# A change to a kernel

A Trainium2 kernel in raw Bass. Each change is traced through the code before it is run; then its result is given, and at the end why.

## The inputs

From the reference program:

~~~python
kernel_name = 'mk_flamingo_gated_d2_seqx_r8_975eb1'
~~~

The reference program's inputs, by name, type and shape:

~~~text
x: float32 [8, 128, 128]
ctx_1024: float32 [8, 128, 128]
g_xattn: float32 [2]
g_ffn: float32 [2]
L0_xattn_w_q: float32 [128, 128]
L0_xattn_b_q: float32 [128]
L0_xattn_w_k: float32 [128, 128]
L0_xattn_b_k: float32 [128]
L0_xattn_w_v: float32 [128, 128]
L0_xattn_b_v: float32 [128]
L0_xattn_w_o: float32 [128, 128]
L0_xattn_b_o: float32 [128]
L0_ffn_w_gate: float32 [512, 128]
L0_ffn_w_up: float32 [512, 128]
L0_ffn_w_down: float32 [128, 512]
L1_xattn_Wq: float32 [128, 128]
L1_xattn_bq: float32 [128]
L1_xattn_Wk: float32 [128, 128]
L1_xattn_bk: float32 [128]
L1_xattn_Wv: float32 [128, 128]
L1_xattn_bv: float32 [128]
L1_xattn_Wo: float32 [128, 128]
L1_xattn_bo: float32 [128]
L1_ffn_Wg: float32 [16, 128]
L1_ffn_We_gate: float32 [16, 64, 128]
L1_ffn_We_up: float32 [16, 64, 128]
L1_ffn_We_down: float32 [16, 128, 64]
L1_ffn_Ws_gate: float32 [256, 128]
L1_ffn_Ws_up: float32 [256, 128]
L1_ffn_Ws_down: float32 [128, 256]
L1_ffn_Wsg: float32 [1, 128]
~~~

## The kernel

This version passes the check below. Parts that the changes do not touch are left out, as marked.

~~~python
from contextlib import ExitStack
import numpy as np
import concourse.bass as bass
from concourse import mybir
F32 = mybir.dt.float32
BF16 = mybir.dt.bfloat16
ALU = mybir.AluOpType
ACT = mybir.ActivationFunctionType
AX = mybir.AxisListType
B, S, D = 8, 128, 128
H, DK = 16, 8
NB = 4
HG = H // NB
INNER = 512
KEYS = 8
HALF = 4
NE, HID, SHARED = 16, 64, 256
NR = NE + 1
NC = (NE * HID + SHARED) // 128
SCALE = float(DK) ** -0.5
EPS = 1e-5
QMIN = 1e-5
MAGIC = 1.5 * 2.0 ** 23
MASKED = -1e30
A_WQ, A_WK, A_ID = 0, 128, 256
A_BQ, A_BK, A_GX, A_GF, A_MK, A_FM = 384, 385, 386, 388, 390, 394
A_1 = 398
A_WV, A_WO, A_BO, A_BV = (A_1 + 128 * k for k in range(4))
A_COLS = A_1 + 512
L_WQ, L_WK, L_WV, L_WO, L_SEES, L_BO, L_BQ = (128 * k for k in range(7))
L_BK, L_BV = 896, 897
L_COLS = 898
def build(nc, x, ctxT, aw, fw, lw, sel, ew, out):
    es = ExitStack()
    with es:
        def sb(name, shape, dt=F32):
            return es.enter_context(nc.sbuf_tensor(name, shape, dt))
        def sem(name):
            return es.enter_context(nc.semaphore(name))
        bank = [es.enter_context(nc.psum_tensor(f"bank{i}", [128, 512], F32)) for i in range(8)]
        x_all = sb("x_all", [128, B * D])
        cT = sb("cT", [128, B * S])
        a = sb("a", [128, A_COLS])
        ones_sq = sb("ones_sq", [128, 128])
        maskb = sb("maskb", [128, 128], BF16)
        identb = sb("identb", [128, 128], BF16)
        fws = sb("fws", [128, 3 * INNER])
        lws = sb("lws", [128, L_COLS])
        sels = sb("sels", [128, NC * 128], BF16)
        ews = sb("ews", [128, NC * 3 * 128 + NR])
        tg = sb("tg", [128, 4])
        stats = sb("stats", [128, B * 6])
        mv = sb("mv", [128, B * 2])
# ... lines 54 to 59 left out
        W = HALF * 128
# ... lines 61 to 64 left out
        qT = sb("qT", [128, B * S])
# ... lines 66 to 69 left out
        qm = sb("qm", [128, B, HG, S])
        mxs = sb("mxs", [128, 2, 2, 32], BF16)
        mT = sb("mT", [128, S], BF16)
# ... lines 73 to 78 left out
        rl = sb("rl", [128, S])
        oT = sb("oT", [128, S])
        fabs = sb("fabs", [128, 3])
        fmean = sb("fmean", [128, 3])
# ... lines 83 to 85 left out
        fq32 = sb("fq32", [128, 3 * INNER])
# ... lines 87 to 121 left out
        whi = sb("whi", [128, B, 3, NR], BF16)
        wr1 = sb("wr1", [128, B, NR])
        wT = sb("wT", [128, B * S], BF16)
        e_sil = full[:, 0:2, :]
        e_t = xnT
        e_h = rest1[:, 0:2, :]
        names = """ld_x0 ld_x1 ld_c0 ld_c1 ld_a1 ld_a2 ld_f ld_l ld_s ld_e stored ident_ok const_ok gates_ok v_ok vz_zero ob_zero ob_ok minus_ok wT_zero
            ln_stats0 ln_stats1 ln_mv0 ln_mv1 ln_ve0 ln_ve1 ln_rstd0 ln_rstd1
            a_xn proj proj_out km_ok qm_ok
            gbo_ok gbo3_ok x_bo x_bo3 a_S a_mx a_hi a_mid a_mT a_mTs a_T a_exp a_sel a_PV a_rl a_on a_y a_res
            w_abs w_sum w_mean w_clip w_scale w_deq w_r32 w_clipd w_q
            f_xn0 f_xn1 f_xstep f_deqr f_xqr f_xqTp f_xqTs f_gp f_up f_silr f_hr f_hstep f_htr
            f_hTp f_hTs f_yp f_res
# ... lines 135 to 137 left out
        sm = {n: sem(n) for n in names}
        block = es.enter_context(nc.Block())
        def values_of(b):
            flat = vz[:, b, :, :, :].rearrange("p j v e -> p (j v e)")
            return bass.AP(flat.tensor, flat.offset,
                           [list(flat.ap[0]), [HG * 32 + DK, NB], [32, HG], [1, DK]])
        J_K, J_X, J_Q, J_V = (0, 4), (1, 5), (2, 6), (3, 7)
        J_RAW, J_KQ, J_VO = 8, 10, 12
        def group_max(p):
            return bank[2 * p][:, 0:2 * HG].rearrange("p (g v) -> p g v", g=2)
        def job_bank(m):
            if m >= J_KQ:
                return bank[0 if m % 2 else 5]
            return bank[4 + m % 2]
        def tok(t, n, w=128):
            return t[:, bass.ts(n, w)]
        def down_bank(n):
            return bank[6 if n >= HALF else 6 + n % 2]
        def spread_of(k):
            return (NC - 1) * (k // NC) + min(k % NC, NC - 2)
        XSTEPS = 4
        STEPS2 = 4
        @block.sync
        def _(sp):
            sp.dma_start(x_all[:, 0:W], x[:, 0:W]).then_inc(sm["ld_x0"], 16)
            sp.dma_start(a[:, 0:A_1], aw[:, 0:A_1]).then_inc(sm["ld_a1"], 16)
            sp.dma_start(x_all[:, W:2 * W], x[:, W:2 * W]).then_inc(sm["ld_x1"], 16)
            sp.dma_start(fws[:, :], fw).then_inc(sm["ld_f"], 16)
            sp.wait_ge(sm["ld_f"], 16)
            sp.dma_start(ews[:, :], ew).then_inc(sm["ld_e"], 16)
            for done, (first, last) in enumerate(((0, W), (W, W + W // 2), (W + W // 2, 2 * W))):
                sp.wait_ge(sm["e_res"], done + 1)
                sp.dma_start(out[:, first:last], x_all[:, first:last]).then_inc(sm["stored"], 16)
            sp.wait_ge(sm["stored"], 48)
        @block.gpsimd
        def _(pool):
            nc.gpsimd.memset(identb[:, :], 0.0).then_inc(sm["ident_ok"], 1)
            nc.gpsimd.memset(maskb[:, :], 0.0).then_inc(sm["ident_ok"], 1)
            pool.wait_ge(sm["ident_ok"], 2)
# ... lines 177 to 205 left out
            def spread_values(s):
                pool.wait_ge(sm["ld_a2"], 16)
                pool.wait_ge(sm["vz_zero"], 1)
                pool.wait_ge(sm["proj_out"], J_V[s] + 1)
                for b in range(HALF * s, HALF * (s + 1)):
                    nc.gpsimd.tensor_tensor(values_of(b),
                                            vraw[:, b * D:(b + 1) * D].rearrange("p (j v d) -> p j v d", j=NB, v=HG),
                                            a[:, A_BV:A_BV + D].rearrange("p (j v d) -> p j v d", j=NB, v=HG),
                                            ALU.add).then_inc(sm["v_ok"], 1)
            def bias_into_x0(s):
                pool.wait_ge(sm["gbo_ok"], 1)
                pool.wait_ge(sm["a_xn"], 2)
                xs = x_all[:, s * W:(s + 1) * W].rearrange("p (b d) -> p b d", d=D)
                nc.gpsimd.tensor_tensor(xs, xs, gbo[:, :].unsqueeze(1).to_broadcast([128, HALF, D]),
                                        ALU.add).then_inc(sm["x_bo"], 1)
            def causal(n, j):
                pool.wait_ge(sm["a_exp"], 4 * n + j + 1)
                probs = pT[:, j, :].rearrange("p (v q) -> p v q", v=HG)
                nc.gpsimd.affine_select(out=probs, in_=probs, compare_op=ALU.is_ge, fill=0.0, base=0,
                                        pattern=[[0, HG], [1, S]], channel_multiplier=-1).then_inc(sm["a_sel"], 1)
            def own_tokens(w, s):
                product, done = ((kb, "k3s"), (vb, "v3s"))[w]
                pool.wait_ge(sm["ld_l"], 16)
                pool.wait_ge(sm["proj_out"], J_RAW + w + 1)
                seen = raw3[:, w, :, s * HALF * KEYS:(s + 1) * HALF * KEYS].rearrange("p i t -> p t i")
                nc.gpsimd.tensor_tensor(product[:, s, :].rearrange("p (t c i) -> p t c i", c=HALF, i=HALF),
                                        seen.unsqueeze(2).to_broadcast([128, HALF * KEYS, HALF, HALF]),
                                        lws[:, L_SEES:L_SEES + H].rearrange("p (c i) -> p c i", c=HALF).unsqueeze(1)
                                        .to_broadcast([128, HALF * KEYS, HALF, HALF]),
                                        ALU.mult).then_inc(sm[done], 1)
            spread_values(0)
            for n in range(B):
                causal(n, 0)
                causal(n, 1)
                if n == 0:
                    bias_into_x0(0)
                elif n == 3:
                    own_tokens(0, 0)
                elif n == 4:
                    own_tokens(1, 0)
                causal(n, 2)
                causal(n, 3)
                if n == 1:
                    spread_values(1)
                elif n == 2:
                    bias_into_x0(1)
                elif n == 3:
                    own_tokens(0, 1)
                elif n == 4:
                    own_tokens(1, 1)
                elif n == 5:
                    rstd_of(1, 0)
            nc.gpsimd.memset(wT[:, :], 0.0).then_inc(sm["wT_zero"], 1)
            rstd_of(1, 1)
            pool.wait_ge(sm["ln_rstd1"], 2)
# ... lines 261 to 265 left out
            def bias_into_x(s):
                pool.wait_ge(sm["n3r"], s + 1)
                xs = x_all[:, s * W:(s + 1) * W].rearrange("p (b d) -> p b d", d=D)
                nc.gpsimd.tensor_tensor(xs, xs, gbo3[:, :].unsqueeze(1).to_broadcast([128, HALF, D]),
                                        ALU.add).then_inc(sm["x_bo3"], 1)
            for s in range(2):
                rstd_of(2, s)
# ... lines 273 to 275 left out
        def _(act):
# ... lines 277 to 283 left out
            def proj_ready(m):
                act.wait_ge(sm["proj"], m + 1)
            def k_copy(s):
                proj_ready(J_K[s])
                nc.scalar.activation(kT[:, s * W:(s + 1) * W], job_bank(J_K[s])[:, :], ACT.Identity,
                                     bias=a[:, A_BK:A_BK + 1]).then_inc(sm["proj_out"], 1)
            def q_copy(s):
                proj_ready(J_Q[s])
                nc.scalar.activation(qT[:, s * W:(s + 1) * W], job_bank(J_Q[s])[:, :], ACT.Identity,
                                     bias=a[:, A_BQ:A_BQ + 1]).then_inc(sm["proj_out"], 1)
            def v_copy(s):
                proj_ready(J_V[s])
                nc.scalar.activation(vraw[:, s * W:(s + 1) * W], job_bank(J_V[s])[:, :],
                                     ACT.Copy).then_inc(sm["proj_out"], 1)
            def xT_copy(s):
                proj_ready(J_X[s])
                nc.scalar.activation(xnT[:, s, :], job_bank(J_X[s])[:, :], ACT.Copy).then_inc(sm["proj_out"], 1)
            def layer1_copy(w):
                proj_ready(J_RAW + w)
                act.wait_ge(sm["ld_l"], 16)
                nc.scalar.activation(raw3[:, w, :, :].rearrange("p i t -> p (i t)"),
                                     job_bank(J_RAW + w)[:, 0:HALF * B * KEYS], ACT.Identity,
                                     bias=lws[:, (L_BK, L_BV)[w]:(L_BK, L_BV)[w] + 1])\
                    .then_inc(sm["proj_out"], 1)
            def kq_copy(s):
                proj_ready(J_KQ + s)
                nc.scalar.activation(kq[:, s, :], job_bank(J_KQ + s)[:, :], ACT.Copy).then_inc(sm["proj_out"], 1)
            def vo_copy(s):
                proj_ready(J_VO + s)
                nc.scalar.activation(vo[:, s, :], job_bank(J_VO + s)[:, :], ACT.Copy).then_inc(sm["proj_out"], 1)
            def half1_masked(v):
                act.wait_ge(sm["proj_out"], J_K[1] + 1)
                nc.scalar.activation(km[:, HALF:B, v, :], kT[:, W:2 * W].rearrange("p (b t) -> p b t", b=HALF),
                                     ACT.Copy, scale=a[:, A_MK + v:A_MK + v + 1]).then_inc(sm["km_ok"], 1)
            def weights_scaled(m):
                act.wait_ge(sm["w_scale"], 1)
                act.wait_ge(sm["const_ok"], 6)
                nc.scalar.activation(fq32[:, bass.ts(m, INNER)], fws[:, bass.ts(m, INNER)], ACT.Identity,
                                     scale=fscale[:, m:m + 1], bias=magic[:, 0:1]).then_inc(sm["w_r32"], 1)
            def weights_out(m):
                act.wait_ge(sm["w_clipd"], m + 1)
                nc.scalar.activation(fq[:, m, :], fq32[:, bass.ts(m, INNER)], ACT.Identity,
                                     bias=magic[:, 1:2]).then_inc(sm["w_q"], 1)
            def max_copy(n, p):
                act.wait_ge(sm["a_mT"], 2 * n + p + 1)
                if n:
                    act.wait_ge(sm["a_T"], 4 * (n - 1) + 2 * p + 2)
                rows = slice(64 * p, 64 * p + 64)
                nc.scalar.activation(mT[rows, :], bank[6 + n % 2][rows, 3 * S:4 * S], ACT.Copy)\
                    .then_inc(sm["a_mTs"], 1)
            def exp(n, j):
                act.wait_ge(sm["a_T"], 4 * n + j + 1)
                if n:
                    act.wait_ge(sm["a_PV"], 4 * (n - 1) + j + 1)
                nc.scalar.activation(pT[:, j, :], bank[j][:, :], ACT.Exp, scale=SCALE).then_inc(sm["a_exp"], 1)
            k_copy(0)
            xT_copy(0)
            q_copy(0)
            v_copy(0)
            max_copy(0, 0)
            act.wait_ge(sm["gates_ok"], 1)
            act.wait_ge(sm["ld_a2"], 16)
            nc.scalar.activation(gbo[:, :], a[:, A_BO:A_BO + D], ACT.Copy, scale=tg[:, 0:1]).then_inc(sm["gbo_ok"], 1)
            act.wait_ge(sm["ld_l"], 16)
            nc.scalar.activation(gbo3[:, :], lws[:, L_BO:L_BO + D], ACT.Copy,
                                 scale=tg[:, 1:2]).then_inc(sm["gbo3_ok"], 1)
            for n in range(B):
                if n:
                    exp(n - 1, 2)
                    exp(n - 1, 3)
                    max_copy(n, 0)
                if n == 1:
                    q_copy(1)
                elif n == 2:
                    layer1_copy(0)
                    half1_masked(1)
                elif n == 3:
                    half1_masked(3)
                elif n == 4:
                    weights_scaled(0)
                elif n == 5:
                    weights_scaled(2)
                elif n == 6:
                    weights_out(0)
                elif n == 7:
                    weights_out(2)
                exp(n, 0)
                exp(n, 1)
                max_copy(n, 1)
                if n == 0:
                    k_copy(1)
                    xT_copy(1)
                elif n == 1:
                    v_copy(1)
                    half1_masked(0)
                elif n == 2:
                    layer1_copy(1)
                    half1_masked(2)
                elif n == 4:
                    weights_scaled(1)
                elif n == 6:
                    weights_out(1)
            exp(B - 1, 2)
            exp(B - 1, 3)
            nc.scalar.activation(table[:, 0:1], tg[:, 0:1], ACT.Silu)
            def xqT_copy(s):
                act.wait_ge(sm["f_xqTp"], s + 1)
                nc.scalar.activation(f_xqT[:, s * W:(s + 1) * W], bank[4 * (1 - s)][:, :].bitcast(BF16)[:, 0:W],
                                     ACT.Copy).then_inc(sm["f_xqTs"], 1)
            def silu(n):
                u = n % 2
                act.wait_ge(sm["f_gp"], n + 1)
                nc.scalar.activation(f_sil[:, u, :], bank[1 + u][:, :], ACT.Silu,
                                     scale=f_deq[:, 0, bass.ds(n, 1)]).then_inc(sm["f_silr"], 1)
            def hidden_scale(n):
                u = n % 2
# ... lines 400 to 404 left out
            def hT_copy(n):
                u = n % 2
                act.wait_ge(sm["f_hTp"], n + 1)
                nc.scalar.activation(f_hqT[:, u, :], bank[5][:, :], ACT.Identity,
                                     bias=magic[:, 1:2]).then_inc(sm["f_hTs"], 1)
            def xT3_copy(s):
                act.wait_ge(sm["t3p"], s + 1)
                nc.scalar.activation(nT3[:, s, :], bank[7 - s][:, :], ACT.Copy).then_inc(sm["t3s"], 1)
            def exp3(s):
                act.wait_ge(sm["s3r"], s + 1)
                nc.scalar.activation(p3[:, s, :], s3[:, s, :], ACT.Exp, scale=SCALE).then_inc(sm["p3r"], 1)
            def pT3_copy(s):
                act.wait_ge(sm["pt3p"], s + 1)
                nc.scalar.activation(pT3[:, s, :], bank[7][:, :], ACT.Copy).then_inc(sm["pt3s"], 1)
            def xT4_copy(s):
                act.wait_ge(sm["t4p"], s + 1)
                nc.scalar.activation(nT4[:, s, :], bank[5 + 2 * s][:, :], ACT.Copy).then_inc(sm["t4s"], 1)
            def logits_copy(s):
                act.wait_ge(sm["lgp"], s + 1)
                nc.scalar.activation(lg[:, s * HALF:(s + 1) * HALF, :],
                                     bank[5 + 2 * s][:, 0:HALF * NR].rearrange("p (b e) -> p b e", e=NR),
                                     ACT.Copy).then_inc(sm["lgs"], 1)
            def shared_tanh(s):
                act.wait_ge(sm["lgs"], s + 1)
                nc.scalar.activation(th[:, s * HALF:(s + 1) * HALF, NE:NR], lg[:, s * HALF:(s + 1) * HALF, NE:NR],
                                     ACT.Tanh, scale=0.5).then_inc(sm["r_th"], 1)
            def chosen_tanh(s):
                act.wait_ge(sm["r_le"], s + 1)
                nc.scalar.activation(th[:, s * HALF:(s + 1) * HALF, 0:NE], le[:, s * HALF:(s + 1) * HALF, :],
                                     ACT.Tanh, scale=0.5).then_inc(sm["r_th"], 1)
            def wT_copy(s):
                act.wait_ge(sm["wTp"], s + 1)
                act.wait_ge(sm["wT_zero"], 1)
                nc.scalar.activation(wT[0:3 * NR, s * W:(s + 1) * W], bank[5 + 2 * s][:, :].bitcast(BF16)[0:3 * NR, 0:W],
                                     ACT.Copy).then_inc(sm["wTs"], 1)
# ... lines 440 to 499 left out
                    chosen_tanh(1)
                elif k == 9:
                    wT_copy(1)
        @block.vector
        def _(dve):
            V = nc.vector
            def aggregate(r, s):
                dve.wait_ge(sm[f"ln_stats{s}"], HALF * (r + 1))
                for b in range(s * HALF, (s + 1) * HALF):
                    V.bn_aggr(mv[:, 2 * b:2 * b + 2], stats[:, 6 * b:6 * b + 6]).then_inc(sm[f"ln_mv{s}"], 1)
            def wait_rstd(r, s):
                dve.wait_ge(sm[f"ln_mv{s}"], HALF * (r + 1))
                dve.wait_ge(sm[f"ln_rstd{s}"], r + 1)
            def normalize(dst, n):
                return V.tensor_scalar(dst, tok(x_all, n), mv[:, bass.ds(2 * n, 1)], rstd[:, bass.ds(n, 1)],
                                       ALU.subtract, ALU.mult)
            for s in range(2):
                dve.wait_ge(sm[f"ld_x{s}"], 16)
                for b in range(s * HALF, (s + 1) * HALF):
                    V.bn_stats(stats[:, 6 * b:6 * b + 6], x_all[:, b * D:(b + 1) * D]).then_inc(sm[f"ln_stats{s}"], 1)
                aggregate(0, s)
            def normalize_half(s):
                wait_rstd(0, s)
                for b in range(HALF):
                    last = normalize(xn[:, s, b * D:(b + 1) * D], HALF * s + b)
                last.then_inc(sm["a_xn"], 1)
            def k_masked(s):
                dve.wait_ge(sm["proj_out"], J_K[s] + 1)
                dve.wait_ge(sm["ld_a1"], 16)
                for v in range(HG):
                    V.tensor_scalar(km[:, HALF * s:HALF * (s + 1), v, :],
                                    kT[:, s * W:(s + 1) * W].rearrange("p (b t) -> p b t", b=HALF),
                                    a[:, A_MK + v:A_MK + v + 1], None, ALU.mult).then_inc(sm["km_ok"], 1)
            def q_masked(s, v):
                dve.wait_ge(sm["proj_out"], J_Q[s] + 1)
                V.tensor_scalar(qm[:, HALF * s:HALF * (s + 1), v, :],
                                qT[:, s * W:(s + 1) * W].rearrange("p (b t) -> p b t", b=HALF),
                                a[:, A_MK + v:A_MK + v + 1], None, ALU.mult).then_inc(sm["qm_ok"], 1)
            normalize_half(0)
            k_masked(0)
            normalize_half(1)
            dve.wait_ge(sm["ld_f"], 16)
            V.tensor_reduce(fabs[:, :], fws[:, :].rearrange("p (m n) -> p m n", m=3), AX.X, ALU.add,
                            apply_absolute_value=True).then_inc(sm["w_abs"], 1)
            for v in range(HG):
                q_masked(0, v)
            def weights_clipped(m):
                dve.wait_ge(sm["w_r32"], m + 1)
                V.tensor_scalar(fq32[:, bass.ts(m, INNER)], fq32[:, bass.ts(m, INNER)], MAGIC + 1.0, MAGIC - 1.0,
                                ALU.min, ALU.max).then_inc(sm["w_clipd"], 1)
            def weight_scales():
                dve.wait_ge(sm["w_sum"], 1)
                V.tensor_scalar(fmean[:, :], bank[7][:, 0:3], 1.0 / (INNER * D), None, ALU.mult).then_inc(sm["w_mean"], 1)
                dve.wait_ge(sm["w_mean"], 1)
                V.tensor_scalar(fclip[:, :], fmean[:, :], QMIN, None, ALU.max).then_inc(sm["w_clip"], 1)
                dve.wait_ge(sm["w_clip"], 1)
                V.reciprocal(fscale[:, :], fclip[:, :]).then_inc(sm["w_scale"], 1)
                V.tensor_tensor(fdown[:, :], fclip[:, 2:3], tg[:, 2:3], ALU.mult).then_inc(sm["w_deq"], 1)
            def heads_out(n):
                dve.wait_ge(sm["a_PV"], 4 * n + 4)
                V.reciprocal(rl[:, :], bank[6 + n % 2][:, S:2 * S]).then_inc(sm["a_rl"], 1)
                dve.wait_ge(sm["a_rl"], n + 1)
                V.tensor_tensor(oT[:, :], bank[6 + n % 2][:, 0:S], rl[:, :], ALU.mult).then_inc(sm["a_on"], 1)
            def residual(n):
                dve.wait_ge(sm["a_y"], n + 1)
                V.scalar_tensor_tensor(tok(x_all, n), bank[6 + n % 2][:, 2 * S:3 * S], tg[:, 0:1], tok(x_all, n),
                                       ALU.mult, ALU.add).then_inc(sm["a_res"], 1)
            def layer_stats(n, s):
                dve.wait_ge(sm["a_res"], n + 1)
                V.bn_stats(tok(stats, n, 6), tok(x_all, n)).then_inc(sm[f"ln_stats{s}"], 1)
            def top(n, j):
                dve.wait_ge(sm["a_S"], 4 * n + j + 1)
                if j % 2:
                    dve.wait_ge(sm["a_mx"], 4 * n + j)
                V.tensor_reduce(group_max(j // 2)[:, j % 2, :], bank[j][:, :].rearrange("p (h k) -> p h k", h=4), AX.X,
                                ALU.max).then_inc(sm["a_mx"], 1)
            def split_max(n, p):
                dve.wait_ge(sm["a_mx"], 4 * n + 2 * p + 2)
                if n:
                    dve.wait_ge(sm["a_mT"], 2 * n + p - 1)
                else:
                    dve.wait_ge(sm["const_ok"], 6)
                V.tensor_copy(mxs[:, p, :, 0:HG], group_max(p)).then_inc(sm["a_hi"], 1)
                dve.wait_ge(sm["a_hi"], 2 * n + p + 1)
                V.tensor_tensor(mxs[:, p, :, HG:2 * HG], group_max(p), mxs[:, p, :, 0:HG],
                                ALU.subtract).then_inc(sm["a_mid"], 1)
# ... lines 586 to 590 left out
            def x_quantize(s):
# ... lines 592 to 596 left out
                V.tensor_reduce(f_a[:, 0, hs], seqs(f_xn), AX.X, ALU.max,
                                apply_absolute_value=True).then_inc(sm["f_xstep"], 1)
                dve.wait_ge(sm["f_xstep"], at(2))
                V.tensor_scalar(f_a[:, 1, hs], f_a[:, 0, hs], QMIN, 1.0 / 127.0, ALU.max, ALU.mult)\
                    .then_inc(sm["f_xstep"], 1)
                dve.wait_ge(sm["f_xstep"], at(3))
                V.reciprocal(f_a[:, 2, hs], f_a[:, 1, hs]).then_inc(sm["f_xstep"], 1)
                V.tensor_scalar(f_deq[:, 0, hs], f_a[:, 1, hs], fclip[:, 0:1], None, ALU.mult).then_inc(sm["f_deqr"], 1)
                V.tensor_scalar(f_deq[:, 1, hs], f_a[:, 1, hs], fclip[:, 1:2], None, ALU.mult).then_inc(sm["f_deqr"], 1)
                dve.wait_ge(sm["f_xstep"], at(4))
                V.tensor_tensor(seqs(f_t), seqs(f_xn), f_a[:, 2, hs].unsqueeze(2).to_broadcast([128, HALF, D]),
                                ALU.mult).then_inc(sm["f_xstep"], 1)
                dve.wait_ge(sm["f_xstep"], at(5))
                V.tensor_scalar(cols(f_xq), cols(f_t), MAGIC, MAGIC, ALU.add, ALU.subtract).then_inc(sm["f_xqr"], 1)
            for n in range(B):
                top(n, 0)
                if n >= 2:
                    if n == 2:
                        dve.wait_ge(sm["x_bo"], 1)
                    elif n == HALF + 2:
                        dve.wait_ge(sm["x_bo"], 2)
                    residual(n - 2)
                top(n, 1)
                split_max(n, 0)
                if n >= 2:
                    layer_stats(n - 2, (n - 2) // HALF)
                if n == 3:
                    q_masked(1, 1)
                elif n == 4:
                    q_masked(1, 3)
                elif n == 5:
                    aggregate(1, 0)
                    weights_clipped(0)
                elif n == 6:
                    weights_clipped(2)
                top(n, 2)
                top(n, 3)
                split_max(n, 1)
                if n:
                    heads_out(n - 1)
                if n == 0:
                    weight_scales()
                elif n == 2:
                    q_masked(1, 0)
                elif n == 3:
                    q_masked(1, 2)
                elif n == 5:
                    weights_clipped(1)
# ... lines 645 to 650 left out
            def ffn_residual(n):
                dve.wait_ge(sm["f_yp"], n + 1)
                V.scalar_tensor_tensor(tok(x_all, n), down_bank(n)[:, 0:D], f_ah[:, n, 3:4], tok(x_all, n),
                                       ALU.mult, ALU.add).then_inc(sm["f_res"], 1)
            def ffn_stats(n):
                dve.wait_ge(sm["f_res"], n + 1)
                V.bn_stats(tok(stats, n, 6), tok(x_all, n)).then_inc(sm[f"ln_stats{n // HALF}"], 1)
# ... lines 658 to 783 left out
            def moe_residual(s, t, first, last):
                xs = x_all[:, s * W + first:s * W + last]
                V.scalar_tensor_tensor(xs, bank[t][:, first:last], tg[:, 3:4], xs, ALU.mult, ALU.add)\
                    .then_inc(sm["e_res"], 1)
# ... lines 788 to 820 left out
            moe_residual(1, 7, 0, W // 2)
            dve.wait_ge(sm["e_yp"], 2 * NC)
            moe_residual(1, 6, W // 2, W)
        @block.tensor
        def _(pe):
            mm = nc.tensor.matmul
            def strip(j):
                return slice(32 * j, 32 * j + 32)
            def job_bank_free(m):
                if m >= 2:
                    pe.wait_ge(sm["proj_out"], m - 1)
            pe.wait_ge(sm["ld_a1"], 16)
            def x_transposes(s):
                pe.wait_ge(sm["a_xn"], s + 1)
                job_bank_free(J_X[s])
                for b in range(HALF):
                    last = nc.tensor.transpose(job_bank(J_X[s])[:, b * S:(b + 1) * S], xn[:, s, b * D:(b + 1) * D], ident)
                last.then_inc(sm["proj"], 1)
            def q_proj(s):
                pe.wait_ge(sm["proj_out"], J_X[s] + 1)
                job_bank_free(J_Q[s])
                mm(job_bank(J_Q[s])[:, :], a[:, A_WQ:A_WQ + D], xnT[:, s, :], start=True, stop=True)\
                    .then_inc(sm["proj"], 1)
            def k_proj(s):
                pe.wait_ge(sm[f"ld_c{s}"], 16)
                job_bank_free(J_K[s])
                mm(job_bank(J_K[s])[:, :], a[:, A_WK:A_WK + D], cT[:, s * W:(s + 1) * W], start=True, stop=True)\
                    .then_inc(sm["proj"], 1)
            def v_proj(s):
                pe.wait_ge(sm["ld_a2"], 16)
                job_bank_free(J_V[s])
                for b in range(HALF):
                    last = mm(job_bank(J_V[s])[:, b * D:(b + 1) * D],
                              cT[:, (HALF * s + b) * S:(HALF * s + b + 1) * S],
                              a[:, A_WV:A_WV + D], start=True, stop=True)
                last.then_inc(sm["proj"], 1)
            def weight_sums():
                pe.wait_ge(sm["const_ok"], 3)
                pe.wait_ge(sm["w_abs"], 1)
                mm(bank[7][:, 0:3], ones_sq[:, :], fabs[:, :], start=True, stop=True).then_inc(sm["w_sum"], 1)
            def layer1_proj(w):
                weights = (L_WK, L_WV)[w]
                pe.wait_ge(sm["ld_l"], 16)
                job_bank_free(J_RAW + w)
                for i in range(HALF):
                    for c in range(HALF):
                        last = mm(job_bank(J_RAW + w)[strip(c), i * B * KEYS:(i + 1) * B * KEYS],
                                  lws[:, weights + 32 * c:weights + 32 * c + 32],
                                  cT[:, HALF * c + i:B * S:H],
                                  start=(i == 0), stop=True, skip_group_check=True)
                last.then_inc(sm["proj"], 1)
            def keys_times_queries(s):
                pe.wait_ge(sm["k3s"], s + 1)
                mm(job_bank(J_KQ + s)[:, :], lws[:, L_WQ:L_WQ + D], kb[:, s, :],
                   start=True, stop=True).then_inc(sm["proj"], 1)
            def values_times_outputs(s):
                pe.wait_ge(sm["v3s"], s + 1)
# ... lines 878 to 882 left out
            def y_proj(n):
                pe.wait_ge(sm["a_on"], n + 1)
                mm(bank[6 + n % 2][:, 2 * S:3 * S], oT[:, :], a[:, A_WO:A_WO + D], start=True, stop=True).then_inc(sm["a_y"], 1)
            def score_masks(n, p):
                for j in (2 * p, 2 * p + 1):
                    if n:
                        pe.wait_ge(sm["a_exp"], 4 * (n - 1) + j + 1)
                    mm(bank[j][:, :], identb[:, :], maskb[:, :].unsqueeze(1).to_broadcast([128, 4, S]),
                       start=True, stop=False)
            def scores(n, p):
                if n == HALF and p == 0:
                    pe.wait_ge(sm["km_ok"], 2 * HG)
                for j in (2 * p, 2 * p + 1):
                    mm(bank[j][:, :], qT[strip(j), n * S:(n + 1) * S], km[strip(j), n, :, :].rearrange("p v t -> p (v t)"),
                       start=False, stop=True).then_inc(sm["a_S"], 1)
            def transposed_scores(n, p):
                if n % HALF == 0 and p == 0:
                    pe.wait_ge(sm["qm_ok"], HG * (n // HALF + 1))
                pe.wait_ge(sm["a_mid"], 2 * n + p + 1)
                for j in (2 * p, 2 * p + 1):
                    mm(bank[j][:, :], kT[strip(j), n * S:(n + 1) * S], qm[strip(j), n, :, :].rearrange("p v t -> p (v t)"),
                       start=True, stop=False, skip_group_check=True)
            def max_rows(n, p):
                pe.wait_ge(sm["a_mid"], 2 * n + p + 1)
                if n == 1 and p == 0:
                    pe.wait_ge(sm["w_mean"], 1)
                elif n >= 2 and p == 0:
                    pe.wait_ge(sm["a_res"], n - 1)
                rows = slice(64 * p, 64 * p + 64)
                mm(bank[6 + n % 2][rows, 3 * S:4 * S], mxs[:, p, :, :].rearrange("p g r -> p (g r)"), identb[:, :],
                   start=True, stop=True).then_inc(sm["a_mT"], 1)
            def subtract_max(n, p):
                pe.wait_ge(sm["a_mTs"], 2 * n + p + 1)
                if n == 0 and p == 0:
                    pe.wait_ge(sm["minus_ok"], 1)
                for v in range(HG):
                    for j in (2 * p, 2 * p + 1):
                        last = mm(bank[j][:, v * S:(v + 1) * S], minus[strip(j), v, :], mT[strip(j), :],
                                  start=False, stop=True, skip_group_check=True)
                        if v == HG - 1:
                            last.then_inc(sm["a_T"], 1)
            def heads(n, p):
                if p == 0:
                    pe.wait_ge(sm["v_ok"], n + 1)
                    if n == 0:
                        pe.wait_ge(sm["ob_ok"], NB)
                    elif n >= 2:
                        pe.wait_ge(sm["a_res"], n - 1)
                for j in (2 * p, 2 * p + 1):
                    pe.wait_ge(sm["a_sel"], 4 * n + j + 1)
                    for g in range(HG):
                        mm(bank[6 + n % 2][strip(g), 0:S], vz[:, n, j, g, :], pT[:, j, g * S:(g + 1) * S],
                           start=(j == 0), stop=(j == NB - 1), skip_group_check=True)
                    for g in range(HG):
                        last = mm(bank[6 + n % 2][strip(g), S:2 * S], ob[:, j, :], pT[:, j, g * S:(g + 1) * S],
                                  start=False, stop=(j == NB - 1), skip_group_check=True)
                    last.then_inc(sm["a_PV"], 1)
            k_proj(0)
            x_transposes(0)
            q_proj(0)
            pe.wait_ge(sm["ident_ok"], 4)
            score_masks(0, 0)
            score_masks(0, 1)
            pe.wait_ge(sm["proj_out"], J_Q[0] + 1)
            pe.wait_ge(sm["km_ok"], HG)
            scores(0, 0)
            scores(0, 1)
            v_proj(0)
            weight_sums()
            max_rows(0, 0)
            transposed_scores(0, 0)
            subtract_max(0, 0)
            k_proj(1)
            x_transposes(1)
            for n in range(1, B):
                score_masks(n, 0)
                max_rows(n - 1, 1)
                scores(n, 0)
                transposed_scores(n - 1, 1)
                if n >= 2:
                    y_proj(n - 2)
                subtract_max(n - 1, 1)
                heads(n - 1, 0)
                if n == 1:
                    q_proj(1)
                elif n == 2:
                    layer1_proj(0)
                score_masks(n, 1)
                max_rows(n, 0)
                scores(n, 1)
                transposed_scores(n, 0)
                subtract_max(n, 0)
                heads(n - 1, 1)
                if n == 1:
                    v_proj(1)
                elif n == 2:
                    layer1_proj(1)
            max_rows(B - 1, 1)
            transposed_scores(B - 1, 1)
            y_proj(B - 2)
            subtract_max(B - 1, 1)
            heads(B - 1, 0)
            heads(B - 1, 1)
            def xq_transposes(s):
                pe.wait_ge(sm["f_xqr"], s + 1)
                for b in range(s * HALF, (s + 1) * HALF):
                    c = b - s * HALF
                    last = nc.tensor.transpose(bank[4 * (1 - s)][:, :].bitcast(BF16)[:, c * S:(c + 1) * S],
                                               f_xq[:, b * D:(b + 1) * D], identb[:, :])
                last.then_inc(sm["f_xqTp"], 1)
            pe.wait_ge(sm["proj_out"], J_KQ)
            xq_transposes(0)
            keys_times_queries(0)
            def keep_busy(t, count):
                for _ in range(count):
                    mm(bank[t][:, 0:2 * S], identb[:, :], maskb[:, :].unsqueeze(1).to_broadcast([128, 2, S]),
                       start=True, stop=True)
            def gate_up(n):
                u = n % 2
                if n >= 2:
                    pe.wait_ge(sm["f_silr"], n - 1)
                    pe.wait_ge(sm["f_hr"], n - 1)
                for m, done in enumerate(("f_gp", "f_up")):
                    mm(bank[1 + 2 * m + u][:, :], f_xqT[:, bass.ts(n, S)], fq[:, m, :],
                       start=True, stop=True).then_inc(sm[done], 1)
            def h_transposes(n):
                u = n % 2
# ... lines 1010 to 1027 left out
            def each(s, f):
                for b in range(HALF):
                    last = f(b, slice(b * S, (b + 1) * S))
                return last
            def x3_transposes(s):
                pe.wait_ge(sm["n3r"], s + 1)
                each(s, lambda b, c: nc.tensor.transpose(bank[7 - s][:, c], n3[:, s, c], ident)).then_inc(sm["t3p"], 1)
            def scores3_bias(s):
                if s == 1:
                    pe.wait_ge(sm["x3r"], 1)
                mm(bank[7 * s][:, :], lws[:, L_BQ:L_BQ + 128], kb[:, s, :], start=True, stop=False)
            def scores3(s):
                pe.wait_ge(sm["t3s"], s + 1)
                each(s, lambda b, c: mm(bank[7 * s][:, c], nT3[:, s, c], kq[:, s, c],
                                        start=False, stop=(b == HALF - 1))).then_inc(sm["s3p"], 1)
            def p3_transposes(s):
                pe.wait_ge(sm["pn3r"], s + 1)
                each(s, lambda b, c: nc.tensor.transpose(bank[7][:, c], pn3[:, s, c], ident)).then_inc(sm["pt3p"], 1)
            def y3_proj(s):
                pe.wait_ge(sm["pt3s"], s + 1)
                each(s, lambda b, c: mm(bank[7][:, c], pT3[:, s, c], vo[:, s, c],
                                        start=True, stop=True)).then_inc(sm["y3p"], 1)
# ... lines 1050 to 1065 left out
            def expert(c):
                return [ews[:, (3 * c + m) * 128:(3 * c + m + 1) * 128] for m in range(3)]
# ... lines 1068 to 1191 left out
def kernel(**inputs):
# ... lines 1193 to 1197 left out
    def out_rows(w):
        return w.reshape(NB, HG, DK, D).transpose(1, 0, 2, 3).reshape(D, D)
    def all_rows(v):
        return np.broadcast_to(v.reshape(1, -1), (128, v.size))
    def chunks(w):
        return w.reshape(-1, 128, D).transpose(2, 0, 1)
    def down_chunks(w):
        return w.T.reshape(-1, 128, D).transpose(1, 0, 2)
# ... lines 1206 to 1224 left out
    sel = (0.5 * np.tile((np.arange(NR)[:, None] == owner[None, :]), (3, 1))).astype(ml_dtypes.bfloat16)
# ... lines 1226 to 1235 left out
    args = {k[3:]: nc.dram_tensor(k, v.shape, mybir.dt.from_np(v.dtype), kind="ExternalInput").ap()
            for k, v in arrays.items()}
    out = nc.dram_tensor("out_x", (S, B * D), F32, kind="ExternalOutput").ap()
# ... lines 1239 to 1242 left out
~~~

## The check

Each version is built for the chip and then run in the instruction-level simulator with its race detector on. The run must end, and the outputs must be finite and agree with the reference within bounds. A version can fail by a data race, a semaphore race, a deadlock, NaN or inf, wrong values, a read of memory that it has not written, or a refusal by the build. The simulator fills memory that was never written with NaN and refuses most reads of bytes that still belong to an earlier tile.

## Change 1, to the kernel above

~~~diff
--- before.py
+++ after.py
@@ -37,13 +37,22 @@
             return es.enter_context(nc.sbuf_tensor(name, shape, dt))
         def sem(name):
             return es.enter_context(nc.semaphore(name))
-        bank = [es.enter_context(nc.psum_tensor(f"bank{i}", [128, 512], F32)) for i in range(8)]
+        banks = [es.enter_context(nc.psum_tensor(f"banks{i}", [128, 2 * 512], F32)) for i in range(4)]
+        class Bank:
+            def __init__(self, i):
+                self.pair, self.first = banks[i // 2], 512 * (i % 2)
+            def __getitem__(self, key):
+                rows, cols = key
+                stop = 512 if cols.stop is None else cols.stop
+                return self.pair[rows, self.first + (cols.start or 0):self.first + stop]
+        bank = [Bank(i) for i in range(8)]
         x_all = sb("x_all", [128, B * D])
         cT = sb("cT", [128, B * S])
         a = sb("a", [128, A_COLS])
         ones_sq = sb("ones_sq", [128, 128])
         maskb = sb("maskb", [128, 128], BF16)
         identb = sb("identb", [128, 128], BF16)
+        idle = sb("idle", [128, 2 * S], BF16)
         fws = sb("fws", [128, 3 * INNER])
         lws = sb("lws", [128, L_COLS])
         sels = sb("sels", [128, NC * 128], BF16)
@@ -125,7 +134,7 @@
         e_sil = full[:, 0:2, :]
         e_t = xnT
         e_h = rest1[:, 0:2, :]
-        names = """ld_x0 ld_x1 ld_c0 ld_c1 ld_a1 ld_a2 ld_f ld_l ld_s ld_e stored ident_ok const_ok gates_ok v_ok vz_zero ob_zero ob_ok minus_ok wT_zero
+        names = """ld_x0 ld_x1 ld_c0 ld_c1 ld_a1 ld_a2 ld_f ld_l ld_s ld_e stored idle_ok ident_ok const_ok gates_ok v_ok vz_zero ob_zero ob_ok minus_ok wT_zero
             ln_stats0 ln_stats1 ln_mv0 ln_mv1 ln_ve0 ln_ve1 ln_rstd0 ln_rstd1
             a_xn proj proj_out km_ok qm_ok
             gbo_ok gbo3_ok x_bo x_bo3 a_S a_mx a_hi a_mid a_mT a_mTs a_T a_exp a_sel a_PV a_rl a_on a_y a_res
@@ -151,6 +160,8 @@
             return bank[4 + m % 2]
         def tok(t, n, w=128):
             return t[:, bass.ts(n, w)]
+        def maxima_bank(n):
+            return bank[4 if n >= HALF else 6 + n % 2]
         def down_bank(n):
             return bank[6 if n >= HALF else 6 + n % 2]
         def spread_of(k):
@@ -239,16 +250,16 @@
                 causal(n, 1)
                 if n == 0:
                     bias_into_x0(0)
+                elif n == 1:
+                    bias_into_x0(1)
                 elif n == 3:
                     own_tokens(0, 0)
                 elif n == 4:
                     own_tokens(1, 0)
                 causal(n, 2)
                 causal(n, 3)
-                if n == 1:
+                if n == 2:
                     spread_values(1)
-                elif n == 2:
-                    bias_into_x0(1)
                 elif n == 3:
                     own_tokens(0, 1)
                 elif n == 4:
@@ -315,7 +326,15 @@
                 act.wait_ge(sm["proj_out"], J_K[1] + 1)
                 nc.scalar.activation(km[:, HALF:B, v, :], kT[:, W:2 * W].rearrange("p (b t) -> p b t", b=HALF),
                                      ACT.Copy, scale=a[:, A_MK + v:A_MK + v + 1]).then_inc(sm["km_ok"], 1)
+            def first_queries(v):
+                nc.scalar.activation(qm[:, 0:HALF, v, :], qT[:, 0:W].rearrange("p (b t) -> p b t", b=HALF), ACT.Copy,
+                                     scale=a[:, A_MK + v:A_MK + v + 1]).then_inc(sm["qm_ok"], 1)
+            def weights_abs(m):
+                act.wait_ge(sm["ld_f"], 16)
+                nc.scalar.activation(fq32[:, bass.ts(m, INNER)], fws[:, bass.ts(m, INNER)], ACT.Abs,
+                                     accum_out=fabs[:, m:m + 1]).then_inc(sm["w_abs"], 1)
             def weights_scaled(m):
+                act.wait_ge(sm["w_abs"], 3)
                 act.wait_ge(sm["w_scale"], 1)
                 act.wait_ge(sm["const_ok"], 6)
                 nc.scalar.activation(fq32[:, bass.ts(m, INNER)], fws[:, bass.ts(m, INNER)], ACT.Identity,
@@ -329,7 +348,7 @@
                 if n:
                     act.wait_ge(sm["a_T"], 4 * (n - 1) + 2 * p + 2)
                 rows = slice(64 * p, 64 * p + 64)
-                nc.scalar.activation(mT[rows, :], bank[6 + n % 2][rows, 3 * S:4 * S], ACT.Copy)\
+                nc.scalar.activation(mT[rows, :], maxima_bank(n)[rows, 3 * S:4 * S], ACT.Copy)\
                     .then_inc(sm["a_mTs"], 1)
             def exp(n, j):
                 act.wait_ge(sm["a_T"], 4 * n + j + 1)
@@ -339,6 +358,9 @@
             k_copy(0)
             xT_copy(0)
             q_copy(0)
+            act.wait_ge(sm["proj_out"], J_Q[0] + 1)
+            first_queries(2)
+            first_queries(3)
             v_copy(0)
             max_copy(0, 0)
             act.wait_ge(sm["gates_ok"], 1)
@@ -353,11 +375,14 @@
                     exp(n - 1, 3)
                     max_copy(n, 0)
                 if n == 1:
-                    q_copy(1)
+                    xT_copy(1)
+                    weights_abs(1)
+                    weights_abs(2)
                 elif n == 2:
-                    layer1_copy(0)
+                    v_copy(1)
                     half1_masked(1)
                 elif n == 3:
+                    layer1_copy(1)
                     half1_masked(3)
                 elif n == 4:
                     weights_scaled(0)
@@ -372,12 +397,12 @@
                 max_copy(n, 1)
                 if n == 0:
                     k_copy(1)
-                    xT_copy(1)
+                    weights_abs(0)
                 elif n == 1:
-                    v_copy(1)
+                    q_copy(1)
                     half1_masked(0)
                 elif n == 2:
-                    layer1_copy(1)
+                    layer1_copy(0)
                     half1_masked(2)
                 elif n == 4:
                     weights_scaled(1)
@@ -503,6 +528,7 @@
         @block.vector
         def _(dve):
             V = nc.vector
+            V.memset(idle[:, :], 1.0).then_inc(sm["idle_ok"], 1)
             def aggregate(r, s):
                 dve.wait_ge(sm[f"ln_stats{s}"], HALF * (r + 1))
                 for b in range(s * HALF, (s + 1) * HALF):
@@ -513,7 +539,7 @@
             def normalize(dst, n):
                 return V.tensor_scalar(dst, tok(x_all, n), mv[:, bass.ds(2 * n, 1)], rstd[:, bass.ds(n, 1)],
                                        ALU.subtract, ALU.mult)
-            for s in range(2):
+            def input_stats(s):
                 dve.wait_ge(sm[f"ld_x{s}"], 16)
                 for b in range(s * HALF, (s + 1) * HALF):
                     V.bn_stats(stats[:, 6 * b:6 * b + 6], x_all[:, b * D:(b + 1) * D]).then_inc(sm[f"ln_stats{s}"], 1)
@@ -535,21 +561,19 @@
                 V.tensor_scalar(qm[:, HALF * s:HALF * (s + 1), v, :],
                                 qT[:, s * W:(s + 1) * W].rearrange("p (b t) -> p b t", b=HALF),
                                 a[:, A_MK + v:A_MK + v + 1], None, ALU.mult).then_inc(sm["qm_ok"], 1)
+            input_stats(0)
             normalize_half(0)
             k_masked(0)
-            normalize_half(1)
-            dve.wait_ge(sm["ld_f"], 16)
-            V.tensor_reduce(fabs[:, :], fws[:, :].rearrange("p (m n) -> p m n", m=3), AX.X, ALU.add,
-                            apply_absolute_value=True).then_inc(sm["w_abs"], 1)
-            for v in range(HG):
-                q_masked(0, v)
+            input_stats(1)
+            q_masked(0, 0)
+            q_masked(0, 1)
             def weights_clipped(m):
                 dve.wait_ge(sm["w_r32"], m + 1)
                 V.tensor_scalar(fq32[:, bass.ts(m, INNER)], fq32[:, bass.ts(m, INNER)], MAGIC + 1.0, MAGIC - 1.0,
                                 ALU.min, ALU.max).then_inc(sm["w_clipd"], 1)
             def weight_scales():
                 dve.wait_ge(sm["w_sum"], 1)
-                V.tensor_scalar(fmean[:, :], bank[7][:, 0:3], 1.0 / (INNER * D), None, ALU.mult).then_inc(sm["w_mean"], 1)
+                V.tensor_scalar(fmean[:, :], bank[4][:, 0:3], 1.0 / (INNER * D), None, ALU.mult).then_inc(sm["w_mean"], 1)
                 dve.wait_ge(sm["w_mean"], 1)
                 V.tensor_scalar(fclip[:, :], fmean[:, :], QMIN, None, ALU.max).then_inc(sm["w_clip"], 1)
                 dve.wait_ge(sm["w_clip"], 1)
@@ -567,14 +591,12 @@
             def layer_stats(n, s):
                 dve.wait_ge(sm["a_res"], n + 1)
                 V.bn_stats(tok(stats, n, 6), tok(x_all, n)).then_inc(sm[f"ln_stats{s}"], 1)
-            def top(n, j):
-                dve.wait_ge(sm["a_S"], 4 * n + j + 1)
-                if j % 2:
-                    dve.wait_ge(sm["a_mx"], 4 * n + j)
-                V.tensor_reduce(group_max(j // 2)[:, j % 2, :], bank[j][:, :].rearrange("p (h k) -> p h k", h=4), AX.X,
+            def top(n, p):
+                dve.wait_ge(sm["a_S"], 4 * n + 2 * p + 2)
+                V.tensor_reduce(bank[2 * p][:, 0:2 * HG], banks[p][:, :].rearrange("p (h k) -> p h k", h=2 * HG), AX.X,
                                 ALU.max).then_inc(sm["a_mx"], 1)
             def split_max(n, p):
-                dve.wait_ge(sm["a_mx"], 4 * n + 2 * p + 2)
+                dve.wait_ge(sm["a_mx"], 2 * n + p + 1)
                 if n:
                     dve.wait_ge(sm["a_mT"], 2 * n + p - 1)
                 else:
@@ -610,32 +632,30 @@
                 V.tensor_scalar(cols(f_xq), cols(f_t), MAGIC, MAGIC, ALU.add, ALU.subtract).then_inc(sm["f_xqr"], 1)
             for n in range(B):
                 top(n, 0)
+                split_max(n, 0)
                 if n >= 2:
                     if n == 2:
                         dve.wait_ge(sm["x_bo"], 1)
                     elif n == HALF + 2:
                         dve.wait_ge(sm["x_bo"], 2)
                     residual(n - 2)
-                top(n, 1)
-                split_max(n, 0)
-                if n >= 2:
                     layer_stats(n - 2, (n - 2) // HALF)
-                if n == 3:
+                if n == 2:
+                    weight_scales()
+                elif n == 3:
                     q_masked(1, 1)
-                elif n == 4:
                     q_masked(1, 3)
                 elif n == 5:
                     aggregate(1, 0)
                     weights_clipped(0)
                 elif n == 6:
                     weights_clipped(2)
-                top(n, 2)
-                top(n, 3)
+                top(n, 1)
                 split_max(n, 1)
                 if n:
                     heads_out(n - 1)
                 if n == 0:
-                    weight_scales()
+                    normalize_half(1)
                 elif n == 2:
                     q_masked(1, 0)
                 elif n == 3:
@@ -824,11 +844,16 @@
         @block.tensor
         def _(pe):
             mm = nc.tensor.matmul
+            def keep_busy(t, count):
+                for _ in range(count):
+                    mm(bank[t][:, 0:2 * S], idle[:, 0:128], idle[:, :], start=True, stop=True)
             def strip(j):
                 return slice(32 * j, 32 * j + 32)
             def job_bank_free(m):
                 if m >= 2:
                     pe.wait_ge(sm["proj_out"], m - 1)
+            pe.wait_ge(sm["idle_ok"], 1)
+            keep_busy(0, 28)
             pe.wait_ge(sm["ld_a1"], 16)
             def x_transposes(s):
                 pe.wait_ge(sm["a_xn"], s + 1)
@@ -856,12 +881,15 @@
                 last.then_inc(sm["proj"], 1)
             def weight_sums():
                 pe.wait_ge(sm["const_ok"], 3)
-                pe.wait_ge(sm["w_abs"], 1)
-                mm(bank[7][:, 0:3], ones_sq[:, :], fabs[:, :], start=True, stop=True).then_inc(sm["w_sum"], 1)
+                pe.wait_ge(sm["w_abs"], 3)
+                pe.wait_ge(sm["proj_out"], J_Q[1] + 1)
+                mm(bank[4][:, 0:3], ones_sq[:, :], fabs[:, :], start=True, stop=True).then_inc(sm["w_sum"], 1)
             def layer1_proj(w):
                 weights = (L_WK, L_WV)[w]
                 pe.wait_ge(sm["ld_l"], 16)
                 job_bank_free(J_RAW + w)
+                if w == 0:
+                    pe.wait_ge(sm["w_mean"], 1)
                 for i in range(HALF):
                     for c in range(HALF):
                         last = mm(job_bank(J_RAW + w)[strip(c), i * B * KEYS:(i + 1) * B * KEYS],
@@ -904,12 +932,12 @@
                        start=True, stop=False, skip_group_check=True)
             def max_rows(n, p):
                 pe.wait_ge(sm["a_mid"], 2 * n + p + 1)
-                if n == 1 and p == 0:
-                    pe.wait_ge(sm["w_mean"], 1)
-                elif n >= 2 and p == 0:
+                if n == HALF and p == 0:
+                    pe.wait_ge(sm["proj_out"], J_RAW + 1)
+                elif 2 <= n < HALF and p == 0:
                     pe.wait_ge(sm["a_res"], n - 1)
                 rows = slice(64 * p, 64 * p + 64)
-                mm(bank[6 + n % 2][rows, 3 * S:4 * S], mxs[:, p, :, :].rearrange("p g r -> p (g r)"), identb[:, :],
+                mm(maxima_bank(n)[rows, 3 * S:4 * S], mxs[:, p, :, :].rearrange("p g r -> p (g r)"), identb[:, :],
                    start=True, stop=True).then_inc(sm["a_mT"], 1)
             def subtract_max(n, p):
                 pe.wait_ge(sm["a_mTs"], 2 * n + p + 1)
@@ -938,7 +966,9 @@
                                   start=False, stop=(j == NB - 1), skip_group_check=True)
                     last.then_inc(sm["a_PV"], 1)
             k_proj(0)
+            keep_busy(0, 10)
             x_transposes(0)
+            keep_busy(0, 4)
             q_proj(0)
             pe.wait_ge(sm["ident_ok"], 4)
             score_masks(0, 0)
@@ -948,12 +978,10 @@
             scores(0, 0)
             scores(0, 1)
             v_proj(0)
-            weight_sums()
             max_rows(0, 0)
             transposed_scores(0, 0)
             subtract_max(0, 0)
             k_proj(1)
-            x_transposes(1)
             for n in range(1, B):
                 score_masks(n, 0)
                 max_rows(n - 1, 1)
@@ -964,9 +992,12 @@
                 subtract_max(n - 1, 1)
                 heads(n - 1, 0)
                 if n == 1:
-                    q_proj(1)
+                    x_transposes(1)
                 elif n == 2:
-                    layer1_proj(0)
+                    v_proj(1)
+                    weight_sums()
+                elif n == 3:
+                    layer1_proj(1)
                 score_masks(n, 1)
                 max_rows(n, 0)
                 scores(n, 1)
@@ -974,9 +1005,9 @@
                 subtract_max(n, 0)
                 heads(n - 1, 1)
                 if n == 1:
-                    v_proj(1)
+                    q_proj(1)
                 elif n == 2:
-                    layer1_proj(1)
+                    layer1_proj(0)
             max_rows(B - 1, 1)
             transposed_scores(B - 1, 1)
             y_proj(B - 2)
@@ -993,10 +1024,6 @@
             pe.wait_ge(sm["proj_out"], J_KQ)
             xq_transposes(0)
             keys_times_queries(0)
-            def keep_busy(t, count):
-                for _ in range(count):
-                    mm(bank[t][:, 0:2 * S], identb[:, :], maskb[:, :].unsqueeze(1).to_broadcast([128, 2, S]),
-                       start=True, stop=True)
             def gate_up(n):
                 u = n % 2
                 if n >= 2:
~~~

### Trace

1. Hunks in order.
 - `bank` becomes a `Bank` view onto four [128, 1024] PSUM tensors `banks`. `idle` [128, 256] bf16 and semaphore `idle_ok` are new.
 - `maxima_bank(n)`: bank 4 for n >= 4, else 6 + n % 2.
 - Pool: `bias_into_x0(1)` moves to n=1, `spread_values(1)` to n=2.
 - ACT: new `first_queries` (qm, qm_ok) and `weights_abs` (fq32, fabs, w_abs); `weights_scaled` also waits for w_abs 3; `max_copy` reads `maxima_bank`; the second-half copies are re-slotted.
 - DVE: `idle` memset; `input_stats(s)`; the fws reduction and two `q_masked(0, v)` calls go; `fmean` reads bank 4; `top(n, p)` reduces a bank pair, with a_mx counts halved; residual, `weight_scales` and `normalize_half(1)` move.
 - PE: `keep_busy` is hoisted and uses `idle`; `weight_sums` goes to bank 4; new waits in `layer1_proj` and `max_rows`; jobs are re-slotted.

2. `Bank`. `rows, cols = key` needs a column slice. Printed uses (`[:, :]`, `[:, 0:3]`, `[rows, 3 * S:4 * S]`, `[:, c]` with c a slice) all give one. Bank 5 `[:, :]` is banks2 columns 512:1024, a 2 KiB bank. Four tensors of 4 KiB make the 16 KiB partition. `bitcast(BF16)` now acts on a view with row step 1024; 512 contiguous fp32 still become 1024 bf16, and [0:W] takes 512. Uses in the left-out parts (such as h_transposes) cannot be checked.

3. `idle`. DVE memsets it first and increments idle_ok; PE waits for 1, then `keep_busy(0, 28)`. lhsT is [128,128], rhs [128,256], output 256 fp32 in bank 0, all legal. The first real user of bank 0 is `score_masks(0, 0)` with `start=True`, later on the same PE queue, and matmuls complete in program order. The values are 128.0, finite and overwritten.

4. Do the job numbers still match proj and proj_out? PE order: k0 x0 q0 v0 k1, x1 (n=1), q1 (end n=1), v1 (n=2), raw0 (end n=2), raw1 (n=3): jobs 0 to 9. ACT order: k0 x0 q0 v0, k1 (n=0), x1, q1 (n=1), v1, raw0 (n=2), raw1 (n=3). Both are 0 to 9, so every `m + 1` keeps its meaning. `job_bank_free(m)` waits for m-1, the earlier user of the same parity bank.

5. Bank 4 in detail. q1 is job 6, bank 4. `weight_sums` waits for `J_Q[1] + 1` = 7, so q_copy(1) has finished reading. `fmean` reads after w_sum; raw0 (job 8, bank 4) waits for w_mean. `max_rows(4, 0)` waits for `J_RAW + 1` = 9, i.e. layer1_copy(0) done. No two engines meet on bank 4 there.

6. Is bank 4 safe as a single buffer for n = 4..7? `max_rows(5, 0)` follows `subtract_max(4, 1)` on PE, which waited for a_mTs 10; both copies of n=4 are done. `max_rows(4, 1)` follows `subtract_max(4, 0)`, which waited for a_mTs 9. At the end, `xq_transposes(0)` writes bank 4 after `subtract_max(7, 1)` waited for a_mTs 16. Jobs 10 and 11 use banks 5 and 0. Closed by those a_mTs waits.

7. Banks 6 and 7 for n < 4. The w_mean wait at n=1 is gone, but so is the weight sum from bank 7. n=2 and 3 keep `a_res` n-1. For n >= 4, `heads(n, 0)` carries its own a_res n-1 wait, so heads_out and residual of n-2 are finished before its clear.

8. `top(n, p)`. It waits for a_S 4n+2p+2: 2, 4 at n=0; 14, 16 at n=3; 30, 32 at n=7, so both banks are complete. It reads 1024 fp32 from two banks; the Trainium skill's advanced details say trn2 can read multiple PSUM banks in one instruction. Output columns 0:8 of bank 2p lie in the first group, already consumed before its maximum can be written; groups 1 to 7 lie in columns 128 and up. The order h = 4·(bank)+v is the (g v) of `group_max`. a_mx then counts 2n+p+1: 1, 2, …, 16, which agrees with `split_max`. PE overwrites the pair in `transposed_scores` only after a_mid 2n+p+1.

9. qm_ok. Half 0: ACT v=2,3 and DVE v=0,1, total 4. The wait for 4 could be met early only by a `q_masked(1, ·)`; the first is at DVE n=2 after `top(2, 0)`, whose scores PE issues after that wait. Half 1 gives v=0 (n=2) and 1, 3, 2 (n=3), total 8, as needed at n=4. `first_queries` waits for proj_out 3 before reading qT; the masks in `a` were loaded before PE's first projection, through ld_a1. `scores(4, 0)` reads qT half 1: PE had already waited for proj_out 7.

10. Weights. `weights_abs` waits for ld_f, writes its own fq32 third and `fabs[:, m:m+1]`; three calls raise w_abs to 3. PE reads fabs after 3; `weights_scaled` rewrites fq32 after 3, DVE clips after w_r32. The ScalarE tables page gives an accumulator output that sums along the free dim, so fabs holds the same sum of magnitudes. Whether an alias of fq32 is live at n=0..1 is not printed; fq32 is its own `sb`.

11. Is there a cycle at n=0 and 1? DVE at n=0: top, split_max, top, split_max, `normalize_half(1)`; it needs scores(0, ·) and rstd half 1. `input_stats(1)` follows `k_masked(0)`, which needs only k_copy(0). rstd_of is left out. Pool `bias_into_x0(0)` waits for a_xn 2 after causal(0, 1); DVE's path to a_xn 2 needs no causal. PE n=1: `subtract_max(0, 1)`, `heads(0, 0)` (causal(0, 1)), `x_transposes(1)` (a_xn 2). ACT n=1 reaches `xT_copy(1)` after `max_copy(1, 0)`, whose `max_rows(1, 0)` comes after x_transposes and before q_proj(1), which waits for xT_copy(1). It runs through; job 5's bank needs only v_copy(0).

12. n=2 and 3. DVE: top(2, 0), split_max, residual(0) (y_proj(0), earlier on PE, with a_on from heads_out(0) at DVE n=1), then `weight_scales` on w_sum. PE reaches `weight_sums` after heads(1, 0); q_copy(1) at ACT needs `max_copy(1, 1)`, served at PE n=2's start. ACT `v_copy(1)` waits for v_proj(1), before weight_sums. PE's raw0 waits for w_mean, which DVE gives before `top(2, 1)`. Pool `spread_values(1)` waits for proj_out 8 after causal(2, 3), and v_copy(1) precedes exp(2, 0) on ACT. raw1 at PE n=3 needs proj_out 8; `layer1_copy(1)` waits for it after max_copy(3, 0), later on PE. `own_tokens(0, 0)` at pool n=3 wants 9, which ACT delivers at n=2. No ring.

13. `bias_into_x0(1)` at n=1 writes x_all half 1 after a_xn 2, past input_stats(1) and normalize_half(1) on DVE; residual(4) waits for x_bo 2. `split_max(n, p)` waits for a_mT 2n+p-1 before overwriting mxs[p], exactly max_rows(n-1, p).

14. Weighing: no fault is found in the printed lines. The riskiest access is bank 4 shared by sums, raw0 and maxima, closed by `w_mean` and `proj_out, J_RAW + 1`. What remains are the `Bank` views in left-out code and hidden aliases. The forecast is a pass.

Verdict before the run: it passes the check (chance of passing: 84 in 100).

### Result

The version passed the check. It also gave the right result on a Trainium2 chip.

## Why change 1 passed

A near version produced NaN or inf:

~~~text
NonfiniteError: rl has 4096 nonfinite elements, 25%
~~~

From that version to this one:

~~~diff
--- before.py
+++ after.py
@@ -161,6 +161,6 @@
         def tok(t, n, w=128):
             return t[:, bass.ts(n, w)]
-        def maxima_bank(n, p):
-            return bank[6 + (n + 1 - p) % 2]
+        def maxima_bank(n):
+            return bank[4 if n >= HALF else 6 + n % 2]
         def down_bank(n):
             return bank[6 if n >= HALF else 6 + n % 2]
@@ -349,5 +349,5 @@
                     act.wait_ge(sm["a_T"], 4 * (n - 1) + 2 * p + 2)
                 rows = slice(64 * p, 64 * p + 64)
-                nc.scalar.activation(mT[rows, :], maxima_bank(n, p)[rows, 3 * S:4 * S], ACT.Copy)\
+                nc.scalar.activation(mT[rows, :], maxima_bank(n)[rows, 3 * S:4 * S], ACT.Copy)\
                     .then_inc(sm["a_mTs"], 1)
             def exp(n, j):
@@ -933,8 +933,10 @@
             def max_rows(n, p):
                 pe.wait_ge(sm["a_mid"], 2 * n + p + 1)
-                if n >= 3 and p == 0:
-                    pe.wait_ge(sm["a_res"], n - 2)
+                if n == HALF and p == 0:
+                    pe.wait_ge(sm["proj_out"], J_RAW + 1)
+                elif 2 <= n < HALF and p == 0:
+                    pe.wait_ge(sm["a_res"], n - 1)
                 rows = slice(64 * p, 64 * p + 64)
-                mm(maxima_bank(n, p)[rows, 3 * S:4 * S], mxs[:, p, :, :].rearrange("p g r -> p (g r)"), identb[:, :],
+                mm(maxima_bank(n)[rows, 3 * S:4 * S], mxs[:, p, :, :].rearrange("p g r -> p (g r)"), identb[:, :],
                    start=True, stop=True).then_inc(sm["a_mT"], 1)
             def subtract_max(n, p):
~~~

The easiest place to break is the `has_written` state of banks 6 and 7. In the PE loop `max_rows(n, 0)` stands between `heads(n - 1, 0)` and `heads(n - 1, 1)`, while that accumulation is open in `bank[6 + (n-1) % 2]`. `max_rows` uses `start=True`. The Trainium skill's PSUM page states that such a matmul clears the bits, not the data, over the whole 2 KiB bank in the quadrants written, here partitions 0 to 63; disjoint columns do not help.

The line that keeps it right is `return bank[4 if n >= HALF else 6 + n % 2]`: `max_rows(n, 0)` goes to the other bank of the pair, or to bank 4.

The near version's `bank[6 + (n + 1 - p) % 2]` gives bank 6 for `max_rows(1, 0)`, the bank of `heads(0, ·)`. The j=2 matmul, with `start=False`, then overwrites the sums of j=0 and 1 on strips 0 and 1. Each j probably fills its own 8 rows of a strip (the stride in `values_of`; `ob`'s contents are not printed), so 16 rows of each strip become zero and `V.reciprocal` gives inf. That is 2 × 16 × 128 = 4096 of 16384 elements, the message's 25%.

A chip should show this too by that page (near version not run there).

The trace in hindsight. The forecast was right. Steps 5, 6 and 7 decided it: they order the users of banks 4, 6 and 7 by `w_mean`, `proj_out`, `a_mTs` and `a_res`, and their counts (7, 9, 10, 16) recompute. They never ask whether the `start=True` of `max_rows(n, 0)` clears an accumulation left open between the two halves of `heads(n - 1, ·)`. Step 7 names only the clear made by `heads`. The main risk was therefore left unexamined, and step 14 ranked bank 4 first. Steps 2 and 10 left open the unprinted uses of `Bank` and possible aliases, and step 11 the left-out `rstd_of`; the pass settles them for this run.

To carry over. When a change moves a `start=True` matmul to another PSUM bank, list the accumulations still open in that bank and those quadrants at its place in the PE queue; waits and disjoint columns do not protect their bits.
